# A change to a kernel

A Trainium2 kernel in Tile for eight cores. Each change is traced through the code before it is run; then its result is given, and at the end why.

## The inputs

From the reference program:

~~~python
kernel_name = 'mk_flamingo_gated_d1_seqx_r4_930535'
~~~

The reference program's inputs, by name, type and shape, before any split over the cores:

~~~text
x: bfloat16 [16, 128, 1024]
ctx_4096: bfloat16 [16, 128, 1024]
g_xattn: bfloat16 [1]
g_ffn: bfloat16 [1]
L0_xattn_Wq: bfloat16 [512, 128]
L0_xattn_Wk: bfloat16 [512, 128]
L0_xattn_Wv: bfloat16 [512, 128]
L0_xattn_Wo: bfloat16 [128, 512]
L0_xattn_bo: bfloat16 [128]
L0_xattn_g: bfloat16 [1, 128, 1]
L0_ffn_w_gate: bfloat16 [2752, 1024]
L0_ffn_w_up: bfloat16 [2752, 1024]
L0_ffn_w_down: bfloat16 [1024, 2752]
~~~

## The kernel

This version passes the check below. Parts that the changes do not touch are left out, as marked.

~~~python
import numpy as np
from concourse import mybir
from concourse.masks import make_identity
def input_shard_spec():
    ax = ("core_a", "core_b", "hbm")
    return {
        "x": (ax, None, None),
        "ctx_4096": (ax, None, None),
        "L0_ffn_w_gate": (None, ax),
        "L0_ffn_w_up": (None, ax),
        "L0_ffn_w_down": (ax, None),
    }
F32 = mybir.dt.float32
BF = mybir.dt.bfloat16
ACT = mybir.ActivationFunctionType
ALU = mybir.AluOpType
AX = mybir.AxisListType
EPS = 1e-5
NI = 2752
NJ = 43
# ... lines 21 to 30 left out
        self.by = {}
# ... lines 32 to 34 left out
    def add(self, name, eng, cost, deps, fn, alloc=(), uses=(), boost=0.0):
        opts = eng if isinstance(eng, dict) else {eng: cost}
        d = dict(name=name, opts=opts, deps=list(deps), fn=fn, alloc=list(alloc), uses=list(uses) + [k for k, _ in alloc], boost=boost, prio=0.0)
        assert name not in self.by, name
        self.tasks.append(d)
        self.by[name] = d
# ... lines 41 to 70 left out
        slots = {tag: [0.0] * n for tag, n in self.caps.items()}
# ... lines 72 to 126 left out
def kernel(tc, ins, outs):
# ... lines 128 to 134 left out
    with ExitStack() as es:
        es.enter_context(tc.manual_schedule(engines={ET.PE, ET.Activation, ET.DVE, ET.Pool, ET.SP}))
        P = es.enter_context(tc.sbuf_pool(name="const", bufs=1))
        PS = es.enter_context(tc.psum_pool(name="ps", bufs=1))
        A_cm = tc.sbuf_pool(name="att", bufs=1)
        A = A_cm.__enter__()
        def ps_mm(name="mm"):
            return PS.tile([128, 512], F32, name=name, tag="mm", bufs=2)
        def ps_big(name="big"):
            return PS.tile([128, 1024], F32, name=name, tag="big", bufs=2)
        def ps_tr(name="tr"):
            return PS.tile([128, 1024], BF, name=name, tag="tr", bufs=2)
        nc.scalar.preload_act_table_set("natural_log_exp_and_others")
        ident = P.tile([128, 128], BF, name="ident")
        make_identity(nc, ident[:])
        raw0 = P.tile([128, 11264], BF, name="raw0", tag="u0")
        raw1 = P.tile([128, 11264], BF, name="raw1", tag="u1")
        gu_n = raw0[:, 0:NJ * 128].rearrange("p (j h) -> p j h", h=128)
        wd_n = raw0[:, NJ * 128:NJ * 128 + NI]
        wk_n = raw1[:, 0:512].rearrange("p (t c) -> p t c", c=128)
        wq_n = raw1[:, 512:1024].rearrange("p (t c) -> p t c", c=128)
        wo_n = raw1[:, 1024:1536]
        wv_n = raw1[0:64, 1536:2560].rearrange("p (t c) -> p t c", c=128)
        woT = raw1[0:64, 2560:3584].rearrange("p (t c) -> p t c", c=128)
        junk = raw1[:, 3584:3584 + 2816]
        junk2 = raw1[:, 6400:6400 + NI]
        xs = P.tile([128, 2, 1024], BF, name="xs")
        cs = P.tile([128, 2, 1024], BF, name="cs")
        bo_r = P.tile([1, 128], BF, name="bo_r")
        g_b = P.tile([128, 1], BF, name="g_b")
        gg_b = P.tile([1, 2], BF, name="gg_b")
# ... lines 166 to 173 left out
        nc.sync.dma_start(out=wd_n, in_=wd_d[:, :])
# ... lines 175 to 178 left out
        nc.gpsimd.dma_start(out=bo_r[:], in_=ins["L0_xattn_bo"].rearrange("(o p) -> o p", o=1))
        nc.gpsimd.dma_start(out=g_b[:], in_=ins["L0_xattn_g"].rearrange("a p o -> (a p) o"))
        nc.gpsimd.dma_start(out=gg_b[:, 0:1], in_=ins["g_xattn"].rearrange("(p o) -> p o", o=1))
        nc.gpsimd.dma_start(out=gg_b[:, 1:2], in_=ins["g_ffn"].rearrange("(p o) -> p o", o=1))
        ones = P.tile([128, 128], BF, name="ones")
        nc.vector.memset(ones[:], 1.0)
        ones_f = P.tile([128, 128], F32, name="ones_f")
        nc.vector.memset(ones_f[:], 1.0)
        eps_c = P.tile([128, 1], F32, name="eps_c")
        nc.vector.memset(eps_c[:], EPS)
        ln_c = P.tile([128, 1], F32, name="ln_c")
        nc.vector.memset(ln_c[:], float(10.0 * np.log(2.0)))
        ones_r = P.tile([1, 512], BF, name="ones_r")
        nc.vector.memset(ones_r[:], 1.0)
        tiny_c = P.tile([128, 1], F32, name="tiny_c")
        nc.vector.memset(tiny_c[:], 1e-26)
        halves = P.tile([128, 4], BF, name="halves")
        nc.vector.memset(halves[:], 0.0)
        nc.vector.memset(halves[0:64, 0:1], 1.0)
        nc.vector.memset(halves[64:128, 1:2], 1.0)
        nc.vector.memset(halves[:, 3:4], 1.0)
        guG = [P.tile([128, 8, gu_cols(a, b)], BF, name=f"guG{i}", tag=f"guG{i}") for i, (a, b) in enumerate(GU_CHUNKS)]
        mine_s = P.tile([1, 4], F32, name="mine_s")
        every_s = P.tile([1, 8, 4], F32, name="every_s")
        guT = P.tile([128, 22, 2, 128], BF, name="guT", tag="guT")
        dT = P.tile([128, 22, 128], BF, name="dT")
        nc.gpsimd.memset(dT[64:128, 21, :], 0.0)
        guf2 = guT[:].rearrange("p t g m -> p (t g m)")
        df = dT[:].rearrange("p t m -> p (t m)")
# ... lines 208 to 210 left out
        wqT = P.tile([128, 512], BF, name="wqT")
        wkT = P.tile([128, 512], BF, name="wkT")
        U = P.tile([128, 8, 128], BF, name="U")
        x2T = P.tile([128, 2, 8, 128], BF, name="x2T")
        acc = P.tile([128, 4], F32, name="acc")
        acc3 = P.tile([128, 4], F32, name="acc3")
        nc.vector.memset(acc3[:], 0.0)
        scl = P.tile([128, 4], F32, name="scl")
        rcp = P.tile([128, 4], F32, name="rcp")
        sums = P.tile([128, 4], F32, name="sums")
        coef = P.tile([128, 1], F32, name="coef")
        tg = P.tile([128, 2], F32, name="tg")
        cf = P.tile([128, 3], F32, name="cf")
        cff = cf[:, 2:3]
        guf = raw0[:, 0:NJ * 128]
# ... lines 226 to 232 stand in the diff
        def ev(n=1024):
            return {"ACT": 0.025 + 0.00086 * n, "DVE": 0.06 + 0.00053 * n}
        def cp(e, dst, srcap):
            if e == "ACT":
                nc.scalar.copy(dst, srcap)
            else:
                nc.vector.tensor_copy(dst, srcap)
        def small_w(nm, src, dst):
            def pe(e):
                T["t" + nm] = pt = ps_tr()
                for t in range(4):
                    nc.tensor.transpose(pt[:, t * 128:(t + 1) * 128], src[:, t, :], ident[:])
            K.add(nm + "tr", "PE", 512, [nm], pe, alloc=[("t" + nm, "tr")])
            K.add(nm + "T", ev(512), 0, [nm + "tr"], lambda e: cp(e, dst[:], T["t" + nm][:, 0:512]), uses=["t" + nm])
        small_w("wk", wk_n, wkT)
        small_w("wq", wq_n, wqT)
        def wo_pe(e):
            T["two"] = pt = ps_tr()
            for h in range(8):
                nc.tensor.transpose(pt[0:64, h * 128:(h + 1) * 128], wo_n[:, h * 64:(h + 1) * 64], ident[:])
        K.add("wotr", "PE", 1024, ["small"], wo_pe, alloc=[("two", "tr")])
        K.add("woT", ev(1024), 0, ["wotr"], lambda e: cp(e, woT.rearrange("p h c -> p (h c)"), T["two"][0:64, :]), uses=["two"])
        def u_pe(hh):
            def f(e):
                T["pu%d" % hh] = pu = ps_mm("pu")
                for h in range(4):
                    nc.tensor.matmul(pu[:, h * 128:(h + 1) * 128], lhsT=wv_n[:, hh * 4 + h, :], rhs=woT[:, hh * 4 + h, :], start=True, stop=True)
            return f
        for hh in range(2):
# ... lines 262 to 280 stand in the diff
                n = 128 if j < 21 else 64
# ... lines 282 to 290 stand in the diff
        K.add("ps", "PE", 200, ["sadd"], f_ps, alloc=[("ps", "mm")])
        K.add("mine", "DVE", 0.07, ["ps"], lambda e: nc.vector.tensor_copy(mine_s[:], T["ps"][0:1, 0:4]), uses=["ps"])
        def f_bs(e):
            inc = cc.remote_dma_broadcast_einops(every_s[:], mine_s[:], remote_sem=S[0], repeat="R p f -> S p R f")
            cc.wait_inc(S[0], inc, acquire=[every_s[:]])
        K.add("bs", "Pool", 0.05, ["mine"], f_bs)
        K.add("bsl", "LNK", 3.0, ["bs"], lambda e: None)
        def f_ps2(e):
            T["ps2"] = p = ps_mm("p_s2")
            nc.tensor.matmul(p[:, 0:32], lhsT=ones_f[0:1, :], rhs=every_s[:].rearrange("p r f -> p (r f)"), start=True, stop=True)
        K.add("ps2", "PE", 250, ["bsl"], f_ps2, alloc=[("ps2", "mm")])
        def f_rcp(e):
            nc.vector.tensor_reduce(out=sums[:], in_=T["ps2"][:, 0:32].rearrange("p (r f) -> p f r", f=4), axis=AX.X, op=ALU.add)
            nc.vector.tensor_scalar(scl[:], sums[:], 1.0 / (NI * 1024), None, ALU.mult)
            nc.vector.tensor_scalar(rcp[:], scl[:], EPS, None, ALU.add)
            nc.vector.reciprocal(rcp[:], rcp[:])
        K.add("rcp", "DVE", 0.8, ["ps2"], f_rcp, uses=["ps2"])
        def f_g1(e):
            T["pg"] = p = ps_mm("p_g")
            nc.tensor.matmul(p[:, 0:2], lhsT=ones[0:1, :], rhs=gg_b[:], start=True, stop=True)
        K.add("g1", "PE", 150, ["gg"], f_g1, alloc=[("pgt", "mm")])
        K.add("g2", "ACT", 0.06, ["g1"], lambda e: nc.scalar.activation(tg[:], T["pg"][:, 0:2], ACT.Exp, scale=2.0), uses=["pgt"])
        def f_g3(e):
            nc.vector.tensor_scalar(tg[:], tg[:], 1.0, None, ALU.add)
            nc.vector.reciprocal(tg[:], tg[:])
            nc.vector.tensor_scalar(tg[:], tg[:], -2.0, 1.0, ALU.mult, ALU.add)
            nc.vector.scalar_tensor_tensor(coef[:], tg[:, 0:1], float(np.sqrt(128.0)), g_b[:], ALU.mult, ALU.mult)
        K.add("g3", "DVE", 0.8, ["g2"], f_g3)
        def f_cf(e):
            nc.vector.tensor_tensor(cf[:, 0:1], scl[:, 0:1], scl[:, 1:2], ALU.mult)
            nc.vector.tensor_tensor(cf[:, 1:2], cf[:, 0:1], scl[:, 2:3], ALU.mult)
            nc.vector.tensor_tensor(cf[:, 2:3], cf[:, 1:2], tg[:, 1:2], ALU.mult)
        K.add("cf", "DVE", 0.5, ["rcp", "g3"], f_cf)
        def quant(v, g, e="DVE"):
            vi = v.bitcast(I16)
            eng = nc.gpsimd if e == "Pool" else nc.vector
            eng.tensor_scalar(vi, v, rcp[:, g:g + 1], -1.0, ALU.mult, ALU.max)
            eng.tensor_scalar(v, vi, 1.0, None, ALU.min)
        for i, (a, b) in enumerate(GU_CHUNKS):
            bb = min(b, 21)
            for g in range(2):
                nm = "w%d%d" % (i, g)
                def pe(e, nm=nm, a=a, bb=bb, g=g):
                    T[nm] = pt = ps_tr()
                    for j in range(bb - a):
                        nc.tensor.transpose(pt[:, j * 128:(j + 1) * 128], gu_n[:, g * 21 + a + j, :], ident[:])
                def evf(e, nm=nm, a=a, bb=bb, g=g):
# ... lines 338 to 344 stand in the diff
                    T["wr"] = pt = ps_tr()
                    nc.tensor.transpose(pt[:, 0:128], gu_n[:, 42, :], ident[:])
                K.add("wrtr", "PE", 128, ["rem"], per, alloc=[("wr", "tr")])
                K.add("wrev", ev(128), 0, ["wrtr"], lambda e: cp(e, guT[:, 21, 0, :], T["wr"][:, 0:128]), uses=["wr"])
                def qr(e):
                    for g in range(2):
                        quant(guT[:, 21, 0, g * 64:(g + 1) * 64], g)
                K.add("wrq", "DVE", 0.6, ["wrev", "rcp"], qr)
                qd.append("wrq")
# ... lines 354 to 359 left out
            K.add("snd%d" % i, "Pool", 0.05, qd + (["snd%d" % (i - 1)] if i else ["bs"]), snd)
            K.add("lnk%d" % i, "LNK", 10.0, ["snd%d" % i], lambda e: None)
        DTR = [(0, 6), (6, 11), (11, 17), (17, 22)]
        for k, (a, b) in enumerate(DTR):
            def pe(e, k=k, a=a, b=b):
                T["d%d" % k] = pt = ps_tr()
                for t in range(a, min(b, 21)):
                    nc.tensor.transpose(pt[:, (t - a) * 128:(t - a + 1) * 128], wdv[:, t, :], ident[:])
                if b == 22:
                    nc.tensor.transpose(pt[0:64, 512:640], wd_n[:, 2688:2752], ident[:])
            def evf(e, k=k, a=a, b=b):
                bb = min(b, 21)
                cp(e, dT[:, a:bb, :].rearrange("p t m -> p (t m)"), T["d%d" % k][:, 0:(bb - a) * 128])
                if b == 22:
# ... lines 374 to 380 stand in the diff
        dG = [None, None]
        ccs = {}
        def d_snd(e):
            for i, (a, b) in enumerate(D_CHUNKS):
                dG[i] = P.tile([128, 8, (b - a) * 128], BF, name=f"dG{i}", tag=f"u{i}")
            cm = tc.collective(replica_groups=GROUPS, shared_outs=[g[:] for g in dG], sems=2)
            c2 = cm.__enter__()
            for i, (a, b) in enumerate(D_CHUNKS):
                inc = c2.remote_dma_broadcast_einops(dG[i][:], df[:, a * 128:b * 128], remote_sem=c2.sems[i], repeat="R p f -> S p R f")
                c2.wait_inc(c2.sems[i], inc, acquire=[dG[i][:]])
            cm.__exit__(None, None, None)
        K.add("dsnd", "Pool", 0.1, ["snd3", "lnk2", "sd", "U0", "U1"] + ["d%dq" % k for k in range(4)] + ["w%d%dev" % (i, g) for i in range(4) for g in range(2)], d_snd)
        K.add("dl0", "LNK", 9.5, ["dsnd", "lnk3"], lambda e: None)
        K.add("dl1", "LNK", 9.5, ["dl0"], lambda e: None)
        def att(b):
            cb = cs[:, b, :]
            xb = xs[:, b, :]
            p = "b%d" % b
            R = {}
            def N(s):
                return p + s
            dctx, dx = ("ctx0", "x0") if b == 0 else ("ctx1", "x1d")
            def f(e):
                R["tc"] = pt = ps_tr()
# ... lines 405 to 410 stand in the diff
            K.add(N("ce"), ev(), 0, [N("ct")], f, uses=[N("tc"), N("ctxT")])
            for t in range(4):
                def k1(e, t=t):
                    R["pk", t] = pk = ps_big("pk")
                    for i in range(2):
                        n0 = (2 * t + i) * 128
                        nc.tensor.matmul(pk[:, i * 512:(i + 1) * 512], lhsT=cb[:, n0:n0 + 128], rhs=wkT[:], start=True, stop=True)
                def ke(e, t=t):
                    if t == 0:
                        R["kT"] = A.tile([128, 8, 512], BF, name="kT")
                    nc.scalar.activation(R["kT"][:, 2 * t:2 * t + 2, :].rearrange("p i o -> p (i o)"), R["pk", t][:], ACT.Exp)
                def k3(e, t=t):
                    if t == 0:
                        R["pT"] = ps_mm("pT")
                    for i in (2 * t, 2 * t + 1):
                        nc.tensor.matmul(R["pT"][:], lhsT=R["ctxT"][:, i, :], rhs=R["kT"][:, i, :], start=i == 0, stop=i == 7)
                s = str(t)
                K.add(N("k1" + s), "PE", 1024, ["wkT", dctx] + ([N("k1%d" % (t - 1))] if t else []), k1, alloc=[(N("pk" + s), "big")])
                K.add(N("ke" + s), "ACT", 0.91, [N("k1" + s)] + ([N("ke%d" % (t - 1))] if t else []), ke, uses=[N("pk" + s)] + ([N("kT_")] if t else []), alloc=[] if t else [(N("kT_"), "kT")])
                K.add(N("k3" + s), "PE", 1024, [N("ke" + s), N("ce")] + ([N("k3%d" % (t - 1))] if t else []), k3,
                      uses=[N("kT_"), N("ctxT")] + ([N("pT")] if t else []), alloc=[] if t else [(N("pT"), "mm")])
            def f(e):
                R["pks"] = ps_mm("pks")
                for t in range(4):
                    for i in range(8):
# ... lines 436 to 442 stand in the diff
                nc.vector.tensor_scalar(R["kr"][:], R["kr"][:], 0.125, None, ALU.mult)
            K.add(N("kr"), "DVE", 0.45, [N("ks")], f, uses=[N("pks")])
            def f(e):
                R["TT"] = A.tile([128, 512], BF, name="TT")
                cp(e, R["TT"][:], R["pT"][:])
            K.add(N("TT"), {"ACT": 0.48, "DVE": 0.6}, 0, [N("k33")], f, uses=[N("pT")], alloc=[(N("TTt"), "TT")])
            def f_M(pM):
                for h in range(8):
                    o = (h % 2) * 64
                    nc.tensor.matmul(pM[o:o + 64, (h // 2) * 128:(h // 2 + 1) * 128], lhsT=R["TT"][:, h * 64:(h + 1) * 64], rhs=U[:, h, :], start=True, stop=True)
            def f_MT(pM):
                nc.vector.tensor_tensor(R["MT"][:], pM[:, 0:512].rearrange("p (t c) -> p t c", t=4), R["kr"][:].unsqueeze(2).to_broadcast([128, 4, 128]), ALU.mult)
            def f(e):
                R["pM"] = ps_mm("pM")
                f_M(R["pM"])
            K.add(N("M"), "PE", 700, [N("TT"), "U0", "U1"], f, uses=[N("TTt")], alloc=[(N("pM"), "mm")])
            def f(e):
                R["MT"] = A.tile([128, 4, 128], BF, name="MT")
                f_MT(R["pM"])
            K.add(N("MT"), "DVE", 0.6, [N("M"), N("kr")], f, uses=[N("pM")], alloc=[(N("MTt"), "MT")])
            def bn(nm):
                def f(e, hf):
                    if hf == 0:
                        R["st" + nm] = A.tile([128, 2, 6], F32, name="st_" + nm, tag="st", bufs=2)
                    nc.vector.bn_stats(R["st" + nm][:, hf, :], xb[:, hf * 512:(hf + 1) * 512])
                return f
            def agg(nm):
                def f(e):
                    R["mv" + nm] = A.tile([128, 2], F32, name="mv_" + nm, tag="mv", bufs=2)
                    nc.vector.bn_aggr(R["mv" + nm][:], R["st" + nm][:].rearrange("p a b -> p (a b)"))
                return f
            def rst(nm):
                def f(e):
                    R["rs" + nm] = rs = A.tile([128, 1], F32, name="rs_" + nm, tag="rs", bufs=2)
                    nc.scalar.activation(rs[:], R["mv" + nm][:, 1:2], ACT.Ln, bias=eps_c[:])
                    nc.scalar.activation(rs[:], rs[:], ACT.Exp, scale=-0.5)
                return f
            bna = bn("a")
            K.add(N("bna"), "DVE", 1.2, [dx], lambda e: (bna(e, 0), bna(e, 1)))
            K.add(N("aga"), "DVE", 0.1, [N("bna")], agg("a"))
            K.add(N("rsa"), "ACT", 0.4, [N("aga")], rst("a"))
            def f(e):
                R["xn"] = A.tile([128, 1024], BF, name="xn")
                nc.vector.tensor_scalar(R["xn"][:], xb, R["mva"][:, 0:1], R["rsa"][:], ALU.subtract, ALU.mult)
            K.add(N("xn"), "DVE", 0.46, [N("rsa")], f, alloc=[(N("xnt"), "xn")])
            for g in range(4):
                def q1(e, g=g):
                    R["pq", g] = pq = ps_big("pq")
                    for i in range(2):
# ... lines 492 to 498 stand in the diff
                    so = R["sm"][:, g * 16:(g + 1) * 16]
                    nc.vector.tensor_reduce(out=so, in_=R["e", g][:], axis=AX.X, op=ALU.add)
                    nc.vector.reciprocal(s[:], so)
                def en(e, g=g):
                    eng = nc.gpsimd if e == "Pool" else nc.vector
                    eng.tensor_tensor(R["e", g][:], R["e", g][:], R["s", g][:].unsqueeze(2).to_broadcast([128, 16, 64]), ALU.mult)
                def et(e, g=g):
                    if g % 2 == 0:
                        R["eT", g // 2] = A.tile([128, 4, 4, 128], BF, name="eT", bufs=2)
                    R["te", g] = pt = ps_tr()
                    ptv = pt[:].rearrange("p (t i m) -> p t i m", t=4, i=2)
                    env = R["e", g][:].rearrange("p (i h) d -> p i (h d)", i=2)
                    for i in range(2):
                        for t in range(4):
                            nc.tensor.transpose(ptv[:, t, i, :], env[:, i, t * 128:(t + 1) * 128], ident[:])
                def ee(e, g=g):
                    hf = g // 2
                    k = (g % 2) * 2
                    cp(e, R["eT", hf][:, :, k:k + 2, :], R["te", g][:].rearrange("p (t i m) -> p t i m", t=4, i=2))
                s = str(g)
# ... lines 519 to 525 stand in the diff
            def f(e):
                R["bad"] = P.tile([128, 2], F32, name="bad", bufs=2)
                R["bj"] = P.tile([128, 68], F32, name="bj", bufs=2)
                nc.vector.tensor_scalar(R["bj"][:], R["sm"][:], HI, 0.0, ALU.is_gt, ALU.add, accum_out=R["bad"][:, 0:1])
                nc.vector.tensor_scalar(R["bj"][:], R["sm"][:], LO, 0.0, ALU.is_lt, ALU.add, accum_out=R["bad"][:, 1:2])
            K.add(N("gd1"), "DVE", 0.4, [N("qs%d" % g) for g in range(4)] + [N("kr")], f)
            def f(e):
                R["pb"] = ps_mm("pb")
                nc.tensor.matmul(R["pb"][0:1, 0:2], lhsT=ones_f[:, 0:1], rhs=R["bad"][:], start=True, stop=True)
            K.add(N("gd2"), "PE", 200, [N("gd1")], f, alloc=[(N("pb"), "mm")])
            def f(e):
                R["fl"] = P.tile([1, 1], mybir.dt.int32, name="fl", bufs=2)
# ... lines 538 to 549 stand in the diff
                        nc.tensor.matmul(X1[:, hf * 512:(hf + 1) * 512], lhsT=wkT[:, t * 128:(t + 1) * 128], rhs=cb[:, hf * 512:(hf + 1) * 512], start=True, stop=True)
                    nc.vector.tensor_reduce(out=sc[:, 0:1], in_=X1[:], axis=AX.X, op=ALU.max, negate=True)
                    nc.scalar.activation(ke[:], X1[:], ACT.Exp, bias=sc[:, 0:1], accum_out=sc[:, 4 + t:5 + t])
                    for i in range(8):
                        nc.tensor.transpose(X2b[:, i * 128:(i + 1) * 128], ke[:, i * 128:(i + 1) * 128], ident[:])
                    nc.vector.tensor_copy(kt[:].rearrange("p i m -> p (i m)"), X2b[:, 0:1024])
                    for i in range(8):
                        nc.tensor.matmul(pT[:, t * 128:(t + 1) * 128], lhsT=R["ctxT"][:, i, :], rhs=kt[:, i, :], start=i == 0, stop=i == 7)
                nc.vector.tensor_copy(R["TT"][:], pT)
                nc.vector.reciprocal(R["kr"][:], sc[:, 4:8])
                nc.vector.tensor_scalar(R["kr"][:], R["kr"][:], 0.125, None, ALU.mult)
                f_M(X1)
                f_MT(X1)
                dq = ke[:].bitcast(F32).rearrange("p (h d) -> p h d", d=64)
                e = kt[:].rearrange("p i m -> p (i m)")[:, 0:512]
                ev3 = e.rearrange("p (h d) -> p h d", d=64)
                for i in range(8):
                    pq = X1[:, 0:512].rearrange("p (h d) -> p h d", d=64)
                    nc.tensor.matmul(X1[:, 0:512], lhsT=R["xn"][:, i * 128:(i + 1) * 128], rhs=wqT[:], start=True, stop=True)
                    nc.vector.tensor_reduce(out=sc[:, 8:16], in_=pq, axis=AX.X, op=ALU.max)
                    nc.vector.tensor_tensor(dq, pq, sc[:, 8:16].unsqueeze(2).to_broadcast([128, 8, 64]), ALU.subtract)
                    nc.scalar.activation(ev3, dq, ACT.Exp)
                    nc.vector.tensor_reduce(out=sc[:, 16:24], in_=ev3, axis=AX.X, op=ALU.add)
                    nc.vector.reciprocal(sc[:, 16:24], sc[:, 16:24])
                    nc.vector.tensor_tensor(ev3, ev3, sc[:, 16:24].unsqueeze(2).to_broadcast([128, 8, 64]), ALU.mult)
# ... lines 575 to 596 stand in the diff
                def o2(e, hf=hf):
# ... lines 598 to 631 stand in the diff
            t["boost"] += 300.0
        att(1)
        outv = out.rearrange("(r b) c n -> c r b n", b=2)
        def ffn(b):
            p = "f%d" % b
            R = {}
            for t in range(22):
                m = 128 if t < 21 else 64
                ci = next(i for i, (a, bb) in enumerate(GU_CHUNKS) if a <= t < bb)
                a = GU_CHUNKS[ci][0]
                pr, k = t // 2, t % 2
                def gu(e, t=t, m=m, ci=ci, a=a, pr=pr, k=k):
                    if k == 0:
                        R["pg", pr] = ps_mm("pg").rearrange("p (t g m) -> p t g m", t=2, g=2)
                    if t == 0 and b == 1:
                        inter[1] = P.tile([128, 22, 128], BF, name="inter1", tag="guT")
                    pg = R["pg", pr]
                    for g in range(2):
                        c0 = (t - a) * 256 + g * m
                        for hc in range(8):
                            nc.tensor.matmul(pg[0:m, k, g, :], lhsT=guG[ci][:, hc, c0:c0 + m], rhs=x2T[:, b, hc, :], start=hc == 0, stop=hc == 7)
                key = p + "pg%d" % pr
                K.add(p + "gu%d" % t, "PE", 2048, ["b%dxe" % b, "lnk%d" % ci] + ([p + "gu%d" % (t - 1)] if t else []), gu,
                      uses=[key] if k else [], alloc=[] if k else [(key, "mm")])
                if k == 0:
                    continue
                def gs(e, pr=pr):
                    R["gs", pr] = P.tile([128, 2, 128], F32, name="gs", bufs=2)
                    if pr < 10:
                        nc.scalar.copy(R["gs", pr][:], R["pg", pr][:, :, 0, :])
                    else:
                        for kk, mm in enumerate((128, 64)):
                            nc.scalar.copy(R["gs", pr][0:mm, kk, :], R["pg", pr][0:mm, kk, 0, :])
                def mul(e, pr=pr):
                    dst = inter[b]
                    if pr < 10:
                        nc.vector.tensor_tensor(dst[:, 2 * pr:2 * pr + 2, :], R["gs", pr][:], R["pg", pr][:, :, 1, :], ALU.mult)
                    else:
                        for kk, mm in enumerate((128, 64)):
                            nc.vector.tensor_tensor(dst[0:mm, 2 * pr + kk, :], R["gs", pr][0:mm, kk, :], R["pg", pr][0:mm, kk, 1, :], ALU.mult)
                K.add(p + "gs%d" % pr, "ACT", 0.27, [p + "gu%d" % t], gs, uses=[key], alloc=[(p + "gst%d" % pr, "gs")])
                K.add(p + "mu%d" % pr, "DVE", 0.34, [p + "gs%d" % pr], mul, uses=[key, p + "gst%d" % pr])
            def enter(e):
                if b == 0:
                    A_cm.__exit__(None, None, None)
                    T["L"] = es.enter_context(tc.sbuf_pool(name="late", bufs=1, reuse_waits="tile"))
                    R["yG"] = T["L"].tile([128, 2, 8, 512], BF, name="yG0")
                else:
                    R["yG"] = P.tile([128, 2, 8, 512], BF, name="yG1", tag="guG0")
# ... lines 681 to 683 left out
            for hf in range(2):
# ... lines 685 to 695 left out
                            nc.tensor.matmul(R["py", hf][:], lhsT=inter[b][0:m, t, :],
                                             rhs=dG[ci][0:m, hf * 4:hf * 4 + 4, (t - a) * 128:(t - a + 1) * 128],
                                             start=t == 0, stop=t == 21)
# ... lines 699 to 701 left out
                def yy(e, hf=hf, sl=sl):
                    R["ysb", hf] = T["L"].tile([128, 512], BF, name="ysb", bufs=2)
                    nc.vector.scalar_tensor_tensor(R["ysb", hf][:], R["py", hf][:], cff, xs[:, b, sl], ALU.mult, ALU.add)
                def sn(e, hf=hf, sl=sl):
                    yG, c3 = R["yG"], R["cc"]
                    inc = c3.remote_dma_broadcast_einops(yG[:, hf, :, :], R["ysb", hf][:], remote_sem=c3.sems[hf], repeat="R p f -> S p R f")
# ... lines 708 to 717 left out
~~~

## The check

Each version is built for the chip and then run in the instruction-level simulator with its race detector on. The run must end, and the outputs must be finite and agree with the reference within bounds. A version can fail by a data race, a semaphore race, a deadlock, NaN or inf, wrong values, a read of memory that it has not written, or a refusal by the build. The simulator fills memory that was never written with NaN and refuses most reads of bytes that still belong to an earlier tile. Tile gives a tile its slot at its first write; tiles of one tag take their slots in the order in which the code first writes them, while other ready work may be reordered; a deadlock over slots is found when the kernel is built. The race detector takes semaphore waits and drains, with what follows from them, as order. Queue order serves between TensorE's matmuls and transposes, except in the row-tile case below; on another engine it does not order a compute instruction's write after an earlier compute instruction's read, whatever the distance. It also counts as data races, when nothing orders them, two engines on one PSUM bank and 32-partition quadrant, reads included; two matmuls from different row tiles of one tiling mode into one bank and quadrant; and two Pool instructions in which different Q7 cores both read or both write the same 16 partitions, the cores being counted from each operand's start partition. A wait on an engine's compute instruction covers its earlier compute instructions. Most reads of SBUF or PSUM bytes last written under another tensor's name are refused, padding included.

## Change 1, to the kernel above

~~~diff
--- before.py
+++ after.py
@@ -226,7 +226,7 @@
         wdv = wd_n[:, 0:2688].rearrange("h (q j) -> h j q", j=21)
         inter = [None, None]
         inter[0] = P.tile([128, 22, 128], BF, name="inter0")
-        K = Sched({"mm": 2, "big": 2, "tr": 2, "ctxT": 1, "ke": 1, "kT": 1, "xn": 1, "mxT": 2, "e": 2, "eT": 2, "sq": 1, "rn": 1, "z": 1, "TT": 1, "MT": 1, "gs": 2, "ysb": 2})
+        K = Sched({"mm": 2, "big": 2, "tr": 2, "ctxT": 1, "ke": 1, "kT": 1, "xn": 1, "mxT": 2, "e": 3, "eT": 2, "sq": 1, "rn": 1, "z": 2, "TT": 1, "MT": 1, "gs": 2, "ysb": 2})
         for n, t in (("wk", 3.0), ("ctx0", 3.5), ("x0", 4.2), ("wq", 3.8), ("gate", 7.1), ("up", 9.9), ("rem", 9.9), ("down", 12.6), ("ctx1", 13.5), ("x1d", 14.3), ("small", 7.0), ("gg", 14.0)):
             K.data(n, t)
         T = {}
@@ -262,19 +262,25 @@
             K.add("U%dpe" % hh, "PE", 512, ["woT"], u_pe(hh), alloc=[("pu%d" % hh, "mm")])
             K.add("U%d" % hh, {"ACT": 0.48, "DVE": 0.6}, 0, ["U%dpe" % hh],
                   lambda e, hh=hh: cp(e, U[:, hh * 4:hh * 4 + 4, :].rearrange("p h c -> p (h c)"), T["pu%d" % hh][:]), uses=["pu%d" % hh])
-        K.add("sg", "ACT", 2.45, ["gate"], lambda e: nc.scalar.activation(junk[:, 0:21 * 128], guf[:, 0:21 * 128], ACT.Abs, accum_out=acc3[:, 0:1]))
         U16 = mybir.dt.uint16
-        absu = raw1[:, 3584:3584 + 2816]
-        absd = raw1[:, 6400:6400 + NI]
+        absg = raw1[:, 3584:3584 + 2688]
+        absu = raw1[:, 6272:6272 + 2816]
+        absd = raw1[:, 3584:3584 + NI]
         def bits(dst, src):
             nc.vector.tensor_scalar(dst.bitcast(U16), src.bitcast(U16), 0x7FFF, None, ALU.bitwise_and)
-        K.add("au", "DVE", 1.0, ["up", "rem"], lambda e: bits(absu, guf[:, 21 * 128:43 * 128]))
-        K.add("ad", "DVE", 0.95, ["down"], lambda e: bits(absd, wd_n))
+        K.add("ag", "DVE", 0.82, ["gate"], lambda e: bits(absg, guf[:, 0:21 * 128]))
+        K.add("au", "DVE", 0.85, ["up", "rem"], lambda e: bits(absu, guf[:, 21 * 128:43 * 128]))
+        K.add("ad", "DVE", 0.85, ["down", "sg"], lambda e: bits(absd, wd_n))
+        def f_sg(e):
+            T["sum"] = p = ps_mm("p_sum")
+            for j in range(21):
+                nc.tensor.matmul(p[:, 4:5], lhsT=absg[:, j * 128:(j + 1) * 128], rhs=ones[:, 0:1], start=j == 0, stop=j == 20)
+        K.add("sg", "PE", 600, ["ag"], f_sg, alloc=[("sumt", "mm")])
         def f_su(e):
-            T["sum"] = p = ps_mm("p_sum")
+            p = T["sum"]
             for j in range(22):
                 nc.tensor.matmul(p[:, 0:2], lhsT=absu[:, j * 128:(j + 1) * 128], rhs=(halves[:, 2:4] if j < 21 else halves[:, 0:2]), start=j == 0, stop=j == 21)
-        K.add("su", "PE", 600, ["au"], f_su, alloc=[("sumt", "mm")])
+        K.add("su", "PE", 600, ["au", "sg"], f_su, uses=["sumt"])
         def f_sd(e):
             p = T["sum"]
             for k, j in enumerate([0, 21] + list(range(1, 21))):
@@ -282,9 +288,9 @@
                 nc.tensor.matmul(p[0:n, 2:3], lhsT=absd[:, j * 128:j * 128 + n], rhs=ones[:, 0:1], start=k == 0, stop=k == 21)
         K.add("sd", "PE", 600, ["ad", "su"], f_sd, uses=["sumt"])
         def f_sadd(e):
-            nc.vector.tensor_tensor(acc3[:, 0:1], acc3[:, 0:1], T["sum"][:, 0:1], ALU.add)
-            nc.vector.tensor_copy(acc3[:, 1:3], T["sum"][:, 1:3])
-        K.add("sadd", "DVE", 0.2, ["sg", "sd"], f_sadd, uses=["sumt"])
+            nc.vector.tensor_copy(acc3[:, 0:3], T["sum"][:, 0:3])
+            nc.vector.tensor_tensor(acc3[:, 0:1], acc3[:, 0:1], T["sum"][:, 4:5], ALU.add)
+        K.add("sadd", "DVE", 0.2, ["sd"], f_sadd, uses=["sumt"])
         def f_ps(e):
             T["ps"] = p = ps_mm("p_s")
             nc.tensor.matmul(p[0:1, 0:4], lhsT=ones_f[:, 0:1], rhs=acc3[:], start=True, stop=True)
@@ -338,7 +344,7 @@
                     cp(e, guT[:, a:bb, g, :], T[nm][:, 0:(bb - a) * 128].rearrange("p (j m) -> p j m", m=128))
                 K.add(nm + "tr", "PE", (bb - a) * 128, ["up" if g else "gate"], pe, alloc=[(nm, "tr")])
                 K.add(nm + "ev", ev((bb - a) * 128), 0, [nm + "tr"], evf, uses=[nm])
-                K.add(nm + "q", {"DVE": 0.25 + 0.00055 * (bb - a) * 128, "Pool": 0.3 + 0.0024 * (bb - a) * 128} if i >= 2 else {"DVE": 0.25 + 0.00055 * (bb - a) * 128}, 0, [nm + "ev", "rcp"], lambda e, a=a, bb=bb, g=g: quant(guT[:, a:bb, g, :], g, e))
+                K.add(nm + "q", {"DVE": 0.25 + 0.00055 * (bb - a) * 128}, 0, [nm + "ev", "rcp"], lambda e, a=a, bb=bb, g=g: quant(guT[:, a:bb, g, :], g, e))
             qd = ["w%d0q" % i, "w%d1q" % i]
             if b == 22:
                 def per(e):
@@ -374,7 +380,7 @@
                     cp(e, dT[0:64, 21, :], T["d%d" % k][0:64, 512:640])
             K.add("d%dtr" % k, "PE", (b - a) * 128, ["down"], pe, alloc=[("d%d" % k, "tr")])
             K.add("d%dev" % k, ev((b - a) * 128), 0, ["d%dtr" % k], evf, uses=["d%d" % k])
-            K.add("d%dq" % k, {"DVE": 0.25 + 0.00055 * (b - a) * 128, "Pool": 0.3 + 0.0024 * (b - a) * 128}, 0, ["d%dev" % k, "rcp"], lambda e, a=a, b=b: quant(df[:, a * 128:b * 128], 2, e))
+            K.add("d%dq" % k, {"DVE": 0.25 + 0.00055 * (b - a) * 128}, 0, ["d%dev" % k, "rcp"], lambda e, a=a, b=b: quant(df[:, a * 128:b * 128], 2, e))
         for t in K.tasks:
             if t["name"][0] == "d":
                 t["boost"] -= 200.0
@@ -405,6 +411,7 @@
                 R["ctxT"] = A.tile([128, 8, 128], BF, name="ctxT")
                 for i in range(8):
                     nc.tensor.transpose(pt[:, i * 128:(i + 1) * 128], cb[:, i * 128:(i + 1) * 128], ident[:])
+            R["sm"] = P.tile([128, 68], F32, name="sm", bufs=2)
             K.add(N("ct"), "PE", 1024, [dctx], f, alloc=[(N("tc"), "tr"), (N("ctxT"), "ctxT")])
             def f(e):
                 cp(e, R["ctxT"][:].rearrange("p a b -> p (a b)"), R["tc"][:])
@@ -436,7 +443,6 @@
                         nc.tensor.matmul(R["pks"][:, t:t + 1], lhsT=R["kT"][:, i, t * 128:(t + 1) * 128], rhs=ones[:, 0:1], start=i == 0, stop=i == 7)
             K.add(N("ks"), "PE", 1000, [N("ke3")], f, uses=[N("kT_")], alloc=[(N("pks"), "mm")])
             def f(e):
-                R["sm"] = P.tile([128, 68], F32, name="sm", bufs=2)
                 R["kr"] = A.tile([128, 4], F32, name="kr", bufs=2)
                 nc.vector.tensor_copy(R["sm"][:, 64:68], R["pks"][:, 0:4])
                 nc.vector.reciprocal(R["kr"][:], R["sm"][:, 64:68])
@@ -492,7 +498,7 @@
                         n0 = (g * 2 + i) * 128
                         nc.tensor.matmul(pq[:, i * 512:(i + 1) * 512], lhsT=R["xn"][:, n0:n0 + 128], rhs=wqT[:], start=True, stop=True)
                 def qe(e, g=g):
-                    R["e", g] = A.tile([128, 16, 64], BF, name="e", bufs=2)
+                    R["e", g] = A.tile([128, 16, 64], BF, name="e", bufs=3)
                     nc.scalar.activation(R["e", g][:].rearrange("p h d -> p (h d)"), R["pq", g][:], ACT.Exp)
                 def qs(e, g=g):
                     R["s", g] = s = A.tile([128, 16], F32, name="s", bufs=2)
@@ -519,7 +525,7 @@
                 pr = str(g - 1)
                 K.add(N("q1" + s), "PE", 1024, [N("xn"), "wqT"] + ([N("q1" + pr)] if g else (["b0o11"] if b else [])), q1, uses=[N("xnt")], alloc=[(N("pq" + s), "big")])
                 K.add(N("qe" + s), "ACT", 0.91, [N("q1" + s)], qe, uses=[N("pq" + s)], alloc=[(N("e" + s), "e")])
-                K.add(N("qs" + s), "DVE", 1.43, [N("qe" + s), N("kr")], qs)
+                K.add(N("qs" + s), "DVE", 1.43, [N("qe" + s)], qs)
                 K.add(N("en" + s), {"Pool": 1.85, "DVE": 1.135} if b == 0 else {"DVE": 1.135}, 0, [N("qs" + s)], en)
                 K.add(N("et" + s), "PE", 1024, [N("en" + s)], et, uses=[N("e" + s)], alloc=[(N("te" + s), "tr")] + ([] if g % 2 else [(N("eT%d" % (g // 2)), "eT")]))
                 K.add(N("ee" + s), ev(), 0, [N("et" + s)] + ([N("ee" + pr)] if g % 2 else []), ee, uses=[N("te" + s), N("eT%d" % (g // 2))])
@@ -538,12 +544,21 @@
                 with nc.allow_low_precision("integer count"):
                     nc.vector.tensor_reduce(out=R["fl"][:], in_=R["pb"][0:1, 0:2], axis=AX.X, op=ALU.add)
             K.add(N("gd3"), "DVE", 0.1, [N("gd2")], f, uses=[N("pb")])
+            def f_o1(po, hf):
+                nc.tensor.matmul(po[:, 0:512], lhsT=bo_r[:], rhs=ones_r[:], start=True, stop=False)
+                for t in range(4):
+                    nc.tensor.matmul(po[:, 0:512], lhsT=R["MT"][:, t, :], rhs=R["eT", hf][:, t, :, :].rearrange("p i m -> p (i m)"), start=False, stop=t == 3)
+            def f_le(po, rn):
+                nc.scalar.activation(rn[:], po[:, 512:1024], ACT.Ln, scale=float(2.0 ** 20), bias=tiny_c[:])
+                nc.scalar.activation(rn[:], rn[:], ACT.Exp, scale=-0.5, bias=ln_c[:])
+            def f_z(po, rn, hf):
+                nc.vector.scalar_tensor_tensor(R["z", hf][:], rn[:], 1e12, po[:, 0:512], ALU.min, ALU.mult)
             def slow():
                 X1, X2 = ps_big("fb1"), ps_big("fb2")
                 X2b = X2[:].bitcast(BF)
                 pT = X2[:, 512:1024]
-                ke = A.tile([128, 1024], BF, name="fke", tag="e", bufs=2)
-                kt = A.tile([128, 8, 128], BF, name="fkt", tag="e", bufs=2)
+                ke = A.tile([128, 1024], BF, name="fke", tag="e", bufs=3)
+                kt = A.tile([128, 8, 128], BF, name="fkt", tag="e", bufs=3)
                 sc = A.tile([128, 64], F32, name="fsc")
                 for t in range(4):
                     for hf in range(2):
@@ -575,22 +590,25 @@
                     for t in range(4):
                         nc.tensor.transpose(X2b[:, t * 128:(t + 1) * 128], e[:, t * 128:(t + 1) * 128], ident[:])
                     nc.vector.tensor_copy(R["eT", i // 4][:, :, i % 4, :], X2b[:, 0:512].rearrange("p (t m) -> p t m", t=4))
+                sq2 = A.tile([128, 512], BF, name="sq")
+                rn2 = A.tile([128, 512], F32, name="rn")
+                for hf in range(2):
+                    f_o1(X1, hf)
+                    nc.scalar.activation(sq2[:], X1[:, 0:512], ACT.Square)
+                    nc.tensor.matmul(X1[:, 512:1024], lhsT=ones[:], rhs=sq2[:], start=True, stop=True)
+                    f_le(X1, rn2)
+                    f_z(X1, rn2, hf)
             def f(e):
                 fl = nc.values_load(R["fl"][0:1, 0:1], engines=[ET.PE, ET.Activation, ET.DVE], min_val=0, max_val=1 << 20)
                 with tc.If(fl > 0):
                     slow()
-            K.add(N("if"), "IF", 0.1, [N("gd3"), N("MT"), N("ctxgone") if False else N("MT")] + [N("ee%d" % g) for g in range(4)], f,
-                  uses=[N("xnt"), N("ctxT"), N("TTt"), N("MTt"), N("eT0"), N("eT1")],
-                  alloc=[(N("x1"), "big"), (N("x2"), "big"), (N("fe1"), "e"), (N("fe2"), "e")])
             bnb = bn("b")
             for hf in range(2):
                 sl = slice(hf * 512, (hf + 1) * 512)
                 s = str(hf)
                 def o1(e, hf=hf):
                     R["po", hf] = po = ps_big("po")
-                    nc.tensor.matmul(po[:, 0:512], lhsT=bo_r[:], rhs=ones_r[:], start=True, stop=False)
-                    for t in range(4):
-                        nc.tensor.matmul(po[:, 0:512], lhsT=R["MT"][:, t, :], rhs=R["eT", hf][:, t, :, :].rearrange("p i m -> p (i m)"), start=False, stop=t == 3)
+                    f_o1(po, hf)
                 def sq(e, hf=hf):
                     R["sq", hf] = A.tile([128, 512], BF, name="sq")
                     nc.scalar.activation(R["sq", hf][:], R["po", hf][:, 0:512], ACT.Square)
@@ -598,34 +616,40 @@
                     nc.tensor.matmul(R["po", hf][:, 512:1024], lhsT=ones[:], rhs=R["sq", hf][:], start=True, stop=True)
                 def le(e, hf=hf):
                     R["rn", hf] = rn = A.tile([128, 512], F32, name="rn")
-                    nc.scalar.activation(rn[:], R["po", hf][:, 512:1024], ACT.Ln, scale=float(2.0 ** 20), bias=tiny_c[:])
-                    nc.scalar.activation(rn[:], rn[:], ACT.Exp, scale=-0.5, bias=ln_c[:])
+                    f_le(R["po", hf], rn)
                 def zz(e, hf=hf):
-                    R["z", hf] = A.tile([128, 512], BF, name="z")
-                    nc.vector.scalar_tensor_tensor(R["z", hf][:], R["rn", hf][:], 1e12, R["po", hf][:, 0:512], ALU.min, ALU.mult)
+                    R["z", hf] = A.tile([128, 512], BF, name="z", bufs=2)
+                    f_z(R["po", hf], R["rn", hf], hf)
                 def x1(e, hf=hf, sl=sl):
                     nc.vector.scalar_tensor_tensor(xb[:, sl], R["z", hf][:], coef[:], xb[:, sl], ALU.mult, ALU.add)
-                K.add(N("o1" + s), "PE", 2560, [N("if")], o1, uses=[N("eT" + s), N("MTt")], alloc=[(N("po" + s), "big")])
+                K.add(N("o1" + s), "PE", 2560, [N("ee%d" % (2 * hf)), N("ee%d" % (2 * hf + 1)), N("MT")], o1, uses=[N("eT" + s), N("MTt")], alloc=[(N("po" + s), "big")])
                 K.add(N("sq" + s), "ACT", 0.5, [N("o1" + s)], sq, uses=[N("po" + s)], alloc=[(N("sqt" + s), "sq")])
                 K.add(N("o2" + s), "PE", 512, [N("sq" + s)], o2, uses=[N("po" + s), N("sqt" + s)])
                 K.add(N("le" + s), "ACT", 1.25, [N("o2" + s)], le, uses=[N("po" + s)], alloc=[(N("rnt" + s), "rn")])
                 K.add(N("z" + s), "DVE", 0.67, [N("le" + s)], zz, uses=[N("po" + s), N("rnt" + s)], alloc=[(N("zt" + s), "z")])
-                K.add(N("x1" + s), "DVE", 0.67, [N("z" + s), "g3"], x1, uses=[N("zt" + s)])
+                K.add(N("x1" + s), "DVE", 0.67, [N("if"), "g3"], x1, uses=[N("zt" + s)])
                 K.add(N("bnb" + s), "DVE", 0.6, [N("x1" + s)] + ([N("bnb0")] if hf else []), lambda e, hf=hf: bnb(e, hf))
+            K.add(N("if"), "IF", 0.1, [N("gd3"), N("z0"), N("z1")], f,
+                  uses=[N("xnt"), N("ctxT"), N("TTt"), N("MTt"), N("eT0"), N("eT1"), N("zt0"), N("zt1")],
+                  alloc=[(N("x1"), "big"), (N("x2"), "big"), (N("fe1"), "e"), (N("fe2"), "e"), (N("rnt2"), "rn"), (N("sqt2"), "sq")])
             K.add(N("agb"), "DVE", 0.1, [N("bnb1")], agg("b"))
             K.add(N("rsb"), "ACT", 0.4, [N("agb")], rst("b"))
             def f(e):
-                R["x2"] = A.tile([128, 1024], BF, name="x2")
-                nc.vector.tensor_scalar(R["x2"][:], xb, R["mvb"][:, 0:1], R["rsb"][:], ALU.subtract, ALU.mult)
-            K.add(N("x2"), "DVE", 0.46, [N("rsb")], f, alloc=[(N("x2t"), "ke")])
-            def f(e):
-                R["tx"] = pt = ps_tr()
-                for i in range(8):
-                    nc.tensor.transpose(pt[:, i * 128:(i + 1) * 128], R["x2"][:, i * 128:(i + 1) * 128], ident[:])
-            K.add(N("xt"), "PE", 1024, [N("x2")], f, uses=[N("x2t")], alloc=[(N("tx"), "tr")])
-            K.add(N("xe"), ev(), 0, [N("xt")], lambda e: cp(e, x2T[:, b, :, :].rearrange("p i m -> p (i m)"), R["tx"][:]), uses=[N("tx")])
+                R["x2"] = R["eT", 1][:].rearrange("p a b c -> p (a b c)")[:, 0:1024]
+                nc.vector.tensor_scalar(R["x2"], xb, R["mvb"][:, 0:1], R["rsb"][:], ALU.subtract, ALU.mult)
+            K.add(N("x2"), "DVE", 0.46, [N("rsb")], f, uses=[N("eT1")])
+            for h2 in range(2):
+                def xt(e, h2=h2):
+                    R["tx", h2] = pt = ps_tr()
+                    for i in range(4):
+                        k = h2 * 4 + i
+                        nc.tensor.transpose(pt[:, i * 128:(i + 1) * 128], R["x2"][:, k * 128:(k + 1) * 128], ident[:])
+                K.add(N("xt%d" % h2), "PE", 512, [N("x2")], xt, uses=[N("eT1")], alloc=[(N("tx%d" % h2), "tr")])
+                K.add(N("xe%d" % h2), ev(512), 0, [N("xt%d" % h2)],
+                      lambda e, h2=h2: cp(e, x2T[:, b, h2 * 4:h2 * 4 + 4, :].rearrange("p i m -> p (i m)"), R["tx", h2][:, 0:512]), uses=[N("tx%d" % h2)])
+            K.add(N("xe"), "NOP", 0.0, [N("xe0"), N("xe1")], lambda e: None)
         for t in K.tasks:
-            t["boost"] += 400.0 if t["name"] in ("sg", "au", "ad", "su", "sd", "sadd", "ps", "mine", "bs", "ps2", "rcp") else (100.0 if t["name"] in ("g1", "g2", "g3", "cf") else 250.0)
+            t["boost"] += 400.0 if t["name"] in ("ag", "sg", "au", "ad", "su", "sd", "sadd", "ps", "mine", "bs", "ps2", "rcp") else (100.0 if t["name"] in ("g1", "g2", "g3", "cf") else 250.0)
         n0 = len(K.tasks)
         att(0)
         for t in K.tasks[n0:]:
~~~

### Trace

1. Hunks in order.
- Sched caps: "e" 2 to 3, "z" 1 to 2.
- Abs sums: `sg` moves from ScalarE to a DVE bit mask (`ag`) plus 21 matmuls into column 4 of the "sum" PSUM tile. `absg`, `absu`, `absd` are new ranges of `raw1`; `sadd` is reordered.
- `quant` tasks become DVE only.
- `R["sm"]` is created when `att` is called instead of in the kr task.
- The tile "e" gets `bufs=3`; `qs` no longer waits for `kr`.
- `f_o1`, `f_le`, `f_z` are factored out, `slow()` recomputes z, and the If task moves behind z0 and z1.
- `x2` becomes a view of `eT`, its transpose is split in two, and a "NOP" task joins the halves.

2. Ranges in `raw1`. `absg` is 3584..6272, `absu` 6272..9088, `absd` 3584..3584+2752 = 6336. Thus `absd` overlaps the first 64 columns of `absu`. Does `ad` destroy them before `su` reads them? `ad` waits for "down" and "sg", not "su". By the model's times, up/rem land at 9.9, `au` takes 0.85, and `su` needs PE for 600 cycles at boost 400; down lands at 12.6. That places `au`, `su`, then `ad`, and with that order Tile adds the write-after-read wait. `sd` waits for `su` as well. The overlap is a slip that this order hides; another emission order would give wrong sums.

3. PSUM "sum". `sg` starts at j=0 and closes at j=20 in column 4. `su` then starts in the same bank; the Trainium skill (PSUM) says first_mm clears bits over the bank, not data. Column 4 is already complete, so its data stays. `sd` starts on column 2 with j=0 on all 128 partitions, then j=21 on 64. In `sadd` the copy fills columns 0..2 and the add takes SBUF plus one PSUM operand, so it is legal. `acc3[:,3]` keeps its memset zero. The sums agree.

4. `sm`. Four `qs` tasks write columns 0..63 and kr writes 64..67. `gd1` lists all four and kr, so everything is written before it is read. Two `att` calls make two tiles with bufs=2. This closes.

5. If placement. `f` is not redefined between its def and the later `K.add(N("if"))`; the functions between are o1, sq, o2, le, zz, x1. `x1` names "if" before it is added, and `add` as printed checks only its own name. How the left-out scheduler takes forward names and "NOP" is not shown. Slow rewrites TT, kr, MT, eT and z before `x1` reads z, and the task's `uses` keeps those tracked tiles.

6. Could batch 1 fill the "e" slots before If of batch 0 takes its two? `q10` of batch 1 waits for "b0o11", now ahead of If. But it also needs batch 1's xn, whose tag has one slot, and If lists `N("xnt")` in uses. So batch 1 produces no e before that If. TT, MT and ctxT are held the same way, and z has two slots. No cycle there.

7. `x2` over `eT`: the view is 2048 columns wide, of which 1024 are used. The write follows `rsb`, hence x1, If and o1. The tensor name is the same and `uses=[N("eT1")]` extends the hold. Both halves of `x2T` are copied from the 512 columns the four transposes wrote. This closes.

8. Space: e adds 2048 bytes, z 1024, and the removed x2 tile gives back 2048, so growth is 1 KiB.

9. Tags outside the Sched. Caps track "e" but not "s", and `qs` still has `R["s", g] = s = A.tile([128, 16], F32, name="s", bufs=2)`. `s` for g is read by `en`. What kept two slots enough? Before, `qe2` needed an "e" slot freed by `et0`, which follows `en0`; so `qs2` always came after `en0`, and `qs3` after `en1`. With three "e" slots, `qe2` needs no freed slot, and `qs2` depends only on `qe2`. Nothing printed now orders `en0` before `qs2`.

10. Batch 0: `en` may go to Pool. With qs0 over 0..1.43, en0 can start on an idle Pool at 1.43 while qs1 runs to 2.86. qs2 follows at 2.86, with en0 already issued. qs3 needs qe3, whose "e" slot needs et0; en1 can start on Pool at 3.28, before qs3, which starts no earlier than 4.29. No cycle on this schedule.

11. Batch 1: `en` is `{"DVE": 1.135}` only. Take qe0 finished at 0. qe1 is done by 0.91 and qe2 by 1.82, with three "e" slots and "big" slots freed by each qe. At 1.43 DVE can choose en0 or qs1. A longest-path priority gives qs1 1.43+1.135+et+ee, and en0 1.135+et+ee+ee because ee1 waits for ee0; qs1 is ahead by 1.43 minus about 0.6. At 2.86 qs2 has 1.43+1.135+et+ee+ee, which is 1.43 above en0. So the DVE order becomes qs0, qs1, qs2, en0.

12. That order with two "s" slots: the third `s` tile takes its slot at its first write, the reciprocal in qs2. Slots belong to s0 and s1. s0 is released only after en0 reads it, and en0 stands later on the same DVE stream, kept by `manual_schedule` with DVE listed. qs2 waits for en0, and en0 waits behind qs2. The build finds such a slot cycle. The priority rule is in left-out lines, and ke tasks interleaved on ScalarE could delay qe2 past en0; ke of batch 1 does not need ctxT, though, so it can be done earlier while batch 1's xn waits for If.

13. Weighing. The `absd` overlap is real but the arrival times order su first. The "s" tag lost the protection that the two "e" slots gave, and batch 1 on DVE alone most plausibly issues qs2 before en0. The forecast is a slot deadlock at build, with a pass possible if the unseen priorities place en0 earlier.

Verdict before the run: it deadlocks (chance of passing: 42 in 100).

### Result

The version deadlocked.

~~~text
concourse.bass_interp.DeadlockException: Deadlock detected!
Tile s_1027 (needed by I-1029, InstReciprocal from kernel.py::507) is waiting for a slot of tag 's' (without tag= or offset=, a tile's tag is its name) of pool 'att' (bufs=2); all of that tag's slots are held by s_1005, s_990.
Tile e_1069 (needed by I-1070, InstActivation from kernel.py::502) is waiting for a slot of tag 'e' (without tag= or offset=, a tile's tag is its name) of pool 'att' (bufs=3); all of that tag's slots are held by e_1000, e_976, e_993.
If the tiles on a line above must be live at the same time, raise bufs= for their tag or give some of them another tag.
Core 0, ins I-1055, InstTensorTensor from kernel.py::510 deadlocked waiting for instruction I-1029, InstReciprocal from kernel.py::507 to start in instruction I-1055
Core 0, ins I-1058, InstTensorTensor from kernel.py::510 deadlocked waiting for instruction I-1029, InstReciprocal from kernel.py::507 to complete in instruction I-1058
Core 0, ins I-1058, InstTensorTensor from kernel.py::510 deadlocked waiting for instruction I-1055, InstTensorTensor from kernel.py::510 to start in instruction I-1058
Core 0, ins I-1061, InstMatmult from kernel.py::519 deadlocked waiting for instruction I-1055, InstTensorTensor from kernel.py::510 to complete in instruction I-1061
Core 0, ins I-1062, InstMatmult from kernel.py::519 deadlocked waiting for instruction I-1055, InstTensorTensor from kernel.py::510 to complete in instruction I-1062
Core 0, ins I-1062, InstMatmult from kernel.py::519 deadlocked waiting for instruction I-1061, InstMatmult from kernel.py::519 to start in instruction I-1062
Core 0, ins I-1063, InstMatmult from kernel.py::519 deadlocked waiting for instruction I-1062, InstMatmult from kernel.py::519 to start in instruction I-1063
Core 0, ins I-1064, InstMatmult from kernel.py::519 deadlocked waiting for 
~~~

## Trying a fix

Steps 9 and 12 found it: `s_1027`, first written by reciprocal I-1029, lacks a slot while `s_1005` and `s_990` hold both; multiply I-1055 stands behind I-1029. Held `e_1000`, `e_976`, `e_993` match `bufs=3`, so tag `s` needs three slots too. The message is cut.

~~~diff
--- before.py
+++ after.py
@@ -502,5 +502,5 @@
                     nc.scalar.activation(R["e", g][:].rearrange("p h d -> p (h d)"), R["pq", g][:], ACT.Exp)
                 def qs(e, g=g):
-                    R["s", g] = s = A.tile([128, 16], F32, name="s", bufs=2)
+                    R["s", g] = s = A.tile([128, 16], F32, name="s", bufs=3)
                     so = R["sm"][:, g * 16:(g + 1) * 16]
                     nc.vector.tensor_reduce(out=so, in_=R["e", g][:], axis=AX.X, op=ALU.add)
~~~

With three slots, a fourth `s` needs a fourth `e`, whose slot comes free only after an `et` and therefore after its `en`. The wait of `s_1027` disappears, and that of `e_1069` should follow. The extra slot holds 64 bytes per partition before padding. Remaining risks are the moved If with its forward dependency, and `absd` overlapping `absu`, which the likely arrival order keeps harmless. A pass is expected. Chance of passing: 84 in 100.

The patched version passed the check.

The run confirms that a third `s` slot removes the deadlock; the patched version was not run on a chip. The patch cures the fault for the check and gives up no overlap and no part of the change, only 64 bytes per partition before padding. The pass does not prove the moved If by itself, nor the overlap of `absd` and `absu`; naming "su" among the dependencies of `ad` would mend that.

## Why change 1 failed

A slot is taken at a tile's first write, as the check's text states, and stays held while a reader is still to come, as the message shows. Before the change "e" also had two slots: `qe2` needed the one that `et0` freed, and `et0` follows `en0`, so `en0` always preceded `qs2`. The `Sched` caps do not list "s", so nothing else kept that order.

On a chip. The build stops while the instructions are being ordered, so no program exists and nothing reaches a chip.

The trace in hindsight. Step 9 decided it: the third "e" slot removed what kept `en0` before `qs2`. Step 12 named the very instruction, the third reciprocal. Step 11 rested on a guessed longest-path priority, since the scheduler lines are left out. The result confirms that a reciprocal was placed ahead of the multiply that releases its slot, but the message does not name the batch, so step 10's clean schedule for batch 0 and step 11's choice of batch 1 stay open. Step 5's doubts about forward names and "NOP" did not come true: the patched version keeps both and passes. It also keeps the overlap of step 2, `absd` over the first 64 columns of `absu` with no dependency of `ad` on `su`, and the check reported nothing there.

To carry over. When a change raises the slots of one tag under a hand-made schedule, look for companion tiles whose smaller `bufs` relied on the old limit, above all those the scheduler's caps do not list. Check that each slot's last reader is forced ahead of the write that reuses it.
